# A change to a kernel

A Trainium2 kernel in raw Bass. Each change is traced through the code before it is run; then its result is given, and at the end why.

## The inputs

From the reference program:

~~~python
kernel_name = 'mk_vit_tower_d1_tok_img512_r4_0a3ec5'
~~~

The reference program's inputs, by name, type and shape:

~~~text
x: float32 [64, 3, 224, 224]
L0_tok_w: float32 [128, 768]
L0_tok_b: float32 [128]
L0_attn_Wq: float32 [512, 128]
L0_attn_Wkv: float32 [1024, 128]
L0_attn_Wo: float32 [128, 512]
L0_ffn_router_w: float32 [11, 128]
L0_ffn_W1: float32 [6, 128, 341]
L0_ffn_b1: float32 [6, 341]
L0_ffn_W2: float32 [6, 341, 128]
L0_ffn_b2: float32 [6, 128]
~~~

## The kernel

This version passes the check below. Parts that the changes do not touch are left out, as marked.

~~~python
import concourse.bass as bass
from concourse import mybir
from contextlib import ExitStack
P = 128
F32 = mybir.dt.float32
F32R = mybir.dt.float32r
U32 = mybir.dt.uint32
I32 = mybir.dt.int32
ALU = mybir.AluOpType
ACT = mybir.ActivationFunctionType
AX = mybir.AxisListType
IMAGES, CHANNELS, SIDE, PATCH = 64, 3, 224, 16
GRID = SIDE // PATCH
PLACES = GRID * GRID
D = 128
K_PATCH = CHANNELS * PATCH * PATCH
KT = K_PATCH // P
ROWS8 = P // PATCH
HEADS, DH = 8, 64
PAIRS = HEADS // 2
EXPERTS, FF, PARTS = 6, 341, 11
FT = -(-EXPERTS * FF // P)
FPAD = FT * P
FEW = EXPERTS // 2
FT_FEW = -(-FEW * FF // P)
EPS = 1e-5
MASKED = -1000000.0
TILES = PLACES * IMAGES // P
HALF_W = GRID // 2
CHUNKS = TILES // HALF_W
BODY = 2 * HALF_W
AHEAD = 3
PACK = AHEAD + 1
BEHIND = 2
START = BEHIND + 1
TURNS = (TILES - PACK - START) // BODY
HALVES = 2
SUMS = GRID - 1
IPAIRS = IMAGES // 2
PT = 2 * PLACES
HP = PLACES // 2
class Tile:
    def __init__(self, turn, k):
        self.turn, self.k = turn, k
    def plus(self, d):
        return Tile(self.turn, self.k + d)
    def count(self, per, extra):
        return self.turn * (per * BODY) + (per * self.k + extra)
    def looped(self):
        return not isinstance(self.turn, int)
    def real(self):
        return self.looped() or 0 <= self.k < TILES
def norms(n):
    first, second = n.plus(AHEAD).real(), n.plus(-1).real()
    return slice(0 if first else 1, 2 if second else 1)
def until(eng, sem, value):
    if not isinstance(value, int) or value > 0:
        eng.wait_ge(sem, value)
def steps(eng, step):
    for n in range(-PACK, START):
        step(Tile(0, n))
    with eng.Fori(0, TURNS) as turn:
        for n in range(START, START + BODY):
            step(Tile(turn, n))
    for n in range(START + TURNS * BODY, TILES + BEHIND):
        step(Tile(0, n))
class Pair:
    def __init__(self, turn, k):
        self.turn, self.k = turn, k
    def plus(self, d):
        return Pair(self.turn, self.k + d)
    def count(self, per, extra):
        return self.turn * (2 * per) + (per * self.k + extra)
    def number(self):
        return self.k if isinstance(self.turn, int) else None
    def first(self):
        return self.number() == 0
    def last(self):
        return self.number() == IPAIRS - 1
def pairs(eng, pair):
    for k in range(2):
        pair(Pair(0, k))
    with eng.Fori(0, (IPAIRS - 4) // 2) as turn:
        for k in range(2, 4):
            pair(Pair(turn, k))
    for k in range(IPAIRS - 2, IPAIRS):
        pair(Pair(0, k))
def build(nc, x, tok_w, tok_b, wq, wkv, wo, router_w, w1, b1, w2, b2, part_w, out):
    h1_dram = nc.dram_tensor("h1_dram", (IMAGES, PLACES, D), F32, kind="Internal").ap()
    ctx = ExitStack()
    with ctx:
        def sb(name, shape, dt=F32, at=ctx):
            return at.enter_context(nc.sbuf_tensor(name, shape, dt))
        def sem(name):
            return ctx.enter_context(nc.semaphore(name))
        z2T = sb("z2T", [P, IMAGES, PLACES])
        w1_raw = sb("w1_raw", [P, FPAD])
        w2_raw = sb("w2_raw", [P, FT, D])
# ... lines 99 to 101 left out
        b2_sb = sb("b2_sb", [EXPERTS, D])
# ... lines 103 to 106 left out
        onehot = sb("onehot", [EXPERTS, FPAD])
# ... lines 108 to 150 left out
        w1_hi = sb("w1_hi", [P, FPAD], F32R, at=two)
        w1_lo = sb("w1_lo", [P, FPAD], F32R, at=two)
        w2_hi = sb("w2_hi", [P, FT, D], F32R, at=two)
# ... lines 154 to 158 left out
        ew = sb("ew", [EXPERTS, IMAGES], at=two)
        ew_unit = sb("ew_unit", [P, FT, IMAGES], at=two)
        b2w = sb("b2w", [P, IMAGES], at=two)
# ... lines 162 to 165 left out
        zp_hi = sb("zp_hi", [P, 2, PT], F32R, at=two)
# ... lines 167 to 174 left out
        bank = [ctx.enter_context(nc.psum_tensor(f"bank{i}", [P, 512], F32)) for i in range(8)]
# ... lines 176 to 178 left out
        tw_in, bias_in, attn_w_in, mlp_w_in = sem("tw_in"), sem("bias_in"), sem("attn_w_in"), sem("mlp_w_in")
# ... lines 180 to 182 left out
        packed = sem("packed")
# ... lines 184 to 195 left out
        pT_ready, pT_done, pv_ready, h1_done = sem("pT_ready"), sem("pT_done"), sem("pv_ready"), sem("h1_done")
        h1_saved = [sem("h1_saved0"), sem("h1_saved1")]
        z2_ready, z2T_ready, z2T_done = sem("z2_ready"), sem("z2T_ready"), sem("z2T_done")
        route_vec, route_pe, route_act, route_pool = \
            sem("route_vec"), sem("route_pe"), sem("route_act"), sem("route_pool")
        w_hi_done, w_lo_done = sem("w_hi_done"), sem("w_lo_done")
        row_summed, second_gate, unit_weights_done = sem("row_summed"), sem("second_gate"), sem("unit_weights_done")
        zp_hi_done, zp_ready = sem("zp_hi_done"), sem("zp_ready")
        up_ready, gelu_done, gw_hi_done, gw_ready, down_done = \
            sem("up_ready"), sem("gelu_done"), sem("gw_hi_done"), sem("gw_ready"), sem("down_done")
# ... lines 206 to 210 left out
        def load_x(eng, r, half):
            for a in range(2):
                src = x[:, :, bass.ds((2 * r + a) * PATCH, PATCH), half * HALF_W * PATCH:(half + 1) * HALF_W * PATCH]
                src = src.rearrange("b c y w -> b c y w")
                for c in range(CHANNELS):
                    eng.dma_start(xbuf[a * IMAGES:(a + 1) * IMAGES, half, c * PATCH:(c + 1) * PATCH, :],
                                  src[:, c, :, :]).then_inc(x_in[half], 16)
        X_DMAS = 2 * CHANNELS * 16
        def by_use(eng, mlp):
            eng.wait_ge(late_known, 1)
            used = eng.value_load(late_used[0:1, 0:1], min_val=0, max_val=1)
            with eng.If(used < 1):
                mlp(FT_FEW)
            with eng.Else():
                mlp(FT)
        @block.sync
        def _(sp):
# ... lines 228 to 234 left out
            rest = EXPERTS * FF - full
            sp.dma_start(w1_raw[:, 0:EXPERTS * FF].rearrange("p (e f) -> p e f", e=EXPERTS),
                          w1.rearrange("e d f -> d e f")).then_inc(mlp_w_in, 16)
            w2_rows = w2.rearrange("e f d -> (e f) d")
            sp.dma_start(w2_raw[:, 0:FT - 1, :], w2_rows[0:full, :].rearrange("(t p) d -> p t d", p=P)).then_inc(mlp_w_in, 16)
            sp.dma_start(w2_raw[0:rest, FT - 1, :], w2_rows[full:full + rest, :]).then_inc(mlp_w_in, 16)
            b1_flat = b1.rearrange("e f -> (e f)")
            sp.dma_start(b1_rows[0:FT - 1, :], b1_flat[0:full].rearrange("(t p) -> t p", p=P)).then_inc(mlp_w_in, 16)
            sp.dma_start(b1_rows[FT - 1:FT, 0:rest], b1_flat[full:full + rest].rearrange("(o p) -> o p", o=1)).then_inc(mlp_w_in, 16)
            sp.dma_start(b2_sb[:, :], b2).then_inc(mlp_w_in, 16)
            sp.dma_start(router_sb[:, :], router_w).then_inc(mlp_w_in, 16)
            sp.dma_start(part_sb[:, :], part_w).then_inc(mlp_w_in, 16)
            def save_h1(m):
                sp.wait_ge(h1_done, m.count(1, 1))
                r2 = m.k // GRID * 2
                w = m.k % GRID
                for a in range(2):
                    place = m.turn * (2 * GRID) + ((r2 + a) * GRID + w)
                    sp.dma_start(h1_dram[:, bass.ds(place, 1), :].rearrange("b o d -> b (o d)"),
                                 h1[a * IMAGES:(a + 1) * IMAGES, m.k % 2, :]).then_inc(h1_saved[m.k % 2], 16)
            def step(n):
                m = n.plus(AHEAD)
                if m.real() and m.k % HALF_W == HALF_W - 1 and (m.looped() or m.k + BODY < TILES):
                    sp.wait_ge(packed, m.count(2, 2))
                    load_x(sp, m.turn + (m.k // BODY + 1), m.k // HALF_W % 2)
                if n.plus(-1).real():
                    save_h1(n.plus(-1))
            steps(sp, step)
            for k in range(2):
                sp.wait_ge(h1_saved[k], 32 * TILES // 2)
            def load_h1(j):
                if j.number() not in (0, 1):
                    sp.wait_ge(o_done, j.count(1, -1))
                for b in range(2):
                    img = j.count(2, b)
                    sp.dma_start(h1_in[:, j.k % 2, 2 * b:2 * b + 2, :],
                                 h1_dram[bass.ds(img, 1), :, :].rearrange("o (p a) d -> (o p) a d", a=2)
                                 ).then_inc(h1_loaded[j.k % 2], 16)
            def save(j):
                sp.wait_ge(o_done, j.count(1, 1))
                for b in range(2):
                    img = j.count(2, b)
                    sp.dma_start(out[bass.ds(img, 1), :, :].rearrange("o (p a) d -> (o p) a d", a=2),
                                 o_sb[:, j.k % 2, 2 * b:2 * b + 2, :]).then_inc(o_saved[j.k % 2], 16)
            def pair(j):
                load_h1(j)
                if not j.first():
                    save(j.plus(-1))
                if j.last():
                    save(j)
# ... lines 285 to 288 left out
        def _(pool):
# ... lines 290 to 292 left out
            pool.memset(b1_rows[:, :], 0.0).then_inc(zeroed, 1)
            pool.memset(w1_raw[:, EXPERTS * FF:FPAD], 0.0).then_inc(zeroed, 1)
            pool.memset(w2_raw[:, FT - 1, :], 0.0).then_inc(zeroed, 1)
            pool.wait_ge(zeroed, 5)
            pool.affine_select(out=ident[:, :], in_=ident[:, :], compare_op=ALU.not_equal, fill=1.0,
# ... lines 298 to 303 left out
            pool.wait_ge(consts, 4)
            pool.memset(onehot[:, :], 1.0).then_inc(route_pool, 1)
            pool.iota(places[:, :], pattern=[[1, PARTS]], base=0, channel_multiplier=0,
                      allow_small_or_imprecise_dtypes=True).then_inc(route_pool, 1)
            pool.wait_ge(route_pool, 2)
            pool.affine_select(out=onehot[:, :], in_=onehot[:, :], compare_op=ALU.is_ge, fill=0.0, base=0,
                               pattern=[[1, FPAD]], channel_multiplier=-FF).then_inc(route_pool, 1)
            pool.wait_ge(route_pool, 3)
            pool.affine_select(out=onehot[:, :], in_=onehot[:, :], compare_op=ALU.is_ge, fill=0.0, base=FF - 1,
                               pattern=[[-1, FPAD]], channel_multiplier=FF).then_inc(route_pool, 1)
            pool.memset(late_expert[:, :], 1.0).then_inc(route_pool, 1)
            pool.wait_ge(route_pool, 5)
            pool.affine_select(out=late_expert[:, :], in_=late_expert[:, :], compare_op=ALU.is_ge, fill=0.0,
                               base=-FEW, pattern=[[0, 1]], channel_multiplier=1).then_inc(route_pool, 1)
            def step(n):
                b = n.k % 2
                if n.real():
                    pool.wait_ge(max_done, n.count(1, 1))
                    pool.tensor_tensor(sm[:, b, :, :], sm[:, b, :, :],
                                       smax[:, b, :].unsqueeze(2).to_broadcast([P, HEADS, IMAGES]),
                                       ALU.subtract).then_inc(shifted, 1)
                if n.real():
                    pool.wait_ge(inv_done, n.count(1, 1))
                    pool.tensor_tensor(pe_[:, b, :, :], pe_[:, b, :, :],
                                       sinv[:, b, :].unsqueeze(2).to_broadcast([P, HEADS, IMAGES]),
                                       ALU.mult).then_inc(p_ready, 1)
            steps(pool, step)
            pool.wait_ge(z2T_done, TILES)
            for k in range(2):
                pool.wait_ge(h1_saved[k], 32 * TILES // 2)
            pool.wait_ge(w_hi_done, 1)
            pool.tensor_tensor(w1_lo[:, :], w1_raw[:, :], w1_hi[:, :].bitcast(F32), ALU.subtract).then_inc(w_lo_done, 1)
            pool.wait_ge(w_hi_done, 2)
            pool.tensor_tensor(w2_lo[:, :, :], w2_raw[:, :, :], w2_hi[:, :, :].bitcast(F32), ALU.subtract).then_inc(w_lo_done, 1)
            def mlp(tiles):
                def weigh(j, t):
                    pool.wait_ge(gelu_done, j.count(tiles, t + 1))
                    if not (j.first() and t < 4):
                        pool.wait_ge(down_done, j.count(tiles, t - 3))
                    if t == 0:
                        pool.wait_ge(ewp_ready, j.count(1, 1))
                    pool.tensor_tensor(gw_hi[:, t % 4, :].rearrange("p (b s) -> p b s", b=2),
                                       g[:, t % 4, :].rearrange("p (b s) -> p b s", b=2),
                                       ewp[:, j.k % 2, t, :].unsqueeze(2).to_broadcast([P, 2, PLACES]),
                                       ALU.mult).then_inc(gw_hi_done, 1)
                def pair(j):
                    for t in range(tiles):
                        weigh(j, t)
                pairs(pool, pair)
            by_use(pool, mlp)
        @block.scalar
        def _(act):
            act.dma_start(tw_raw[:, :], tok_w).then_inc(tw_in, 16)
            act.dma_start(tok_bias[:, :], tok_b.partition_broadcast(P)).then_inc(bias_in, 16)
            nc.scalar.preload_act_table_set("natural_log_exp_and_others")
            for i in range(2):
                act.wait_ge(prep_pe, i + 1)
                act.activation(twT[:, 3 * i:3 * i + 3, :], bank[i][:, 0:3 * P].rearrange("p (k e) -> p k e", e=D),
                               ACT.Copy).then_inc(prep_ev, 1)
            for q in range(2):
                act.wait_ge(prep_pe, 4 + q)
                act.activation(qk_hi[:, q, :, :], bank[4 + q][:, :].rearrange("p (k e) -> p k e", e=D),
                               ACT.Copy, scale=DH ** -0.5).then_inc(prep_hi, 1)
            def guess_rstd(n):
                w = norms(n)
                act.wait_ge(moments_done, n.count(1, AHEAD + 1))
                act.activation(lnv[:, w, :], moments[:, w, 1:2], ACT.Ln, bias=eps[:, 0:1]).then_inc(log_done, 1)
                act.wait_ge(log_done, n.count(1, AHEAD + 1))
                act.activation(guess[:, w, :], lnv[:, w, :], ACT.Exp, scale=-0.5).then_inc(guess_done, 1)
            def take_x(m, h):
                act.wait_ge(xT_ready, m.count(2, h + 1))
                until(act, proj_ready, m.count(1, 0))
                act.activation(xT[:, h, :, :], xT_ps[h][:, 0:3 * P].rearrange("p (k t) -> p k t", t=P),
                               ACT.Copy).then_inc(xT_done, 1)
            def take_vw(n, a):
                act.wait_ge(vw_ready, n.count(2, a + 1))
                if a == 0:
                    until(act, pv_ready, n.count(1, -1))
                act.activation(vw[:, n.k % 2, a, :, :], wide[a][:, :].rearrange("p (t f) -> p t f", f=D),
                               ACT.Copy).then_inc(vw_done, 1)
            def take_kq(m, i):
                act.wait_ge(kq_ready, m.count(2, i + 1))
                if i == 0:
                    until(act, s_ready, m.count(1, 0))
                act.activation(kq[:, 2 * i:2 * i + 2, :, :],
                               wide[i % 2][:, :].rearrange("p (h a t) -> p h a t", a=2, t=P),
                               ACT.Copy).then_inc(kq_done, 1)
            act.wait_ge(consts, 1)
            def step(n):
                emb, nrm, key, prev, last = n.plus(AHEAD), n.plus(2), n.plus(1), n.plus(-1), n.plus(-BEHIND)
                pair_due = n.k % 2 == 1 and key.real()
                norm_due = nrm.real() or last.real()
                if norm_due and n.k % 2 == 0:
                    guess_rstd(n.plus(-1))
                if emb.real():
                    take_x(emb, 0)
                if emb.real() and n.k % 2 == 0:
                    take_x(emb, 1)
                if norm_due and n.k % 2 == 1:
                    guess_rstd(n.plus(-1))
                if n.real():
                    take_vw(n, 0)
                if emb.real() and n.k % 2 == 1:
                    take_x(emb, 1)
                if nrm.real():
                    act.wait_ge(zT_ready, nrm.count(1, 1))
                    act.activation(zT_hi[:, nrm.k % 2, :], y_ps[:, 0:P], ACT.Copy)
                    act.activation(zT[:, nrm.k % HALF_W, :], y_ps[:, 0:P], ACT.Copy).then_inc(zT_done, 1)
                if prev.real():
                    act.wait_ge(pT_ready, prev.count(1, 1))
                    act.activation(pT[:, :, :], t_ps[:, :].rearrange("p (t q) -> p t q", q=P), ACT.Copy).then_inc(pT_done, 1)
                if n.real():
                    act.wait_ge(shifted, n.count(1, 1))
                    act.activation(pe_[:, n.k % 2, :, :], sm[:, n.k % 2, :, :], ACT.Exp).then_inc(exp_done, 1)
                    take_vw(n, 1)
                if pair_due:
                    for i in range(PAIRS):
                        take_kq(key, i)
                if last.real():
                    act.wait_ge(z2T_ready, last.count(1, 1))
                    w0 = last.turn * (2 * GRID) + (last.k // GRID * 2 * GRID + last.k % GRID)
                    for a in range(2):
                        act.activation(z2T[:, :, bass.ds(w0 + a * GRID, 1)].rearrange("p b o -> p (b o)"),
                                       h_ps[:, a * IMAGES:(a + 1) * IMAGES], ACT.Copy).then_inc(z2T_done, 1)
            steps(act, step)
            act.wait_ge(mlp_w_in, 8 * 16)
            act.wait_ge(p_ready, TILES)
            act.wait_ge(h1_saved[0], 32 * TILES // 2)
            act.wait_ge(h1_saved[1], 32 * TILES // 2)
            act.activation(w1_hi[:, :], w1_raw[:, :], ACT.Copy).then_inc(w_hi_done, 1)
            act.activation(w2_hi[:, :, :], w2_raw[:, :, :], ACT.Copy).then_inc(w_hi_done, 1)
            act.wait_ge(route_vec, 3)
            act.activation(gate[:, 1, 0:PARTS], gate[:, 0, 0:PARTS], ACT.Exp, bias=gate[:, 2, 8:9]).then_inc(route_act, 1)
            def mlp(tiles):
                def gelu(j, t):
                    act.wait_ge(up_ready, j.count(tiles, t + 1))
                    if not (j.first() and t < 4):
                        act.wait_ge(gw_ready, j.count(tiles, t - 3))
                    act.activation(g[:, t % 4, :], bank[t % 4][:, 0:PT], ACT.Gelu,
                                   bias=b1_col[:, t:t + 1]).then_inc(gelu_done, 1)
                def split_z(j):
                    until(act, up_ready, j.count(tiles, -tiles))
                    act.activation(zp_hi[:, j.k % 2, :],
                                   z2T[:, bass.ds(j.count(2, 0), 2), :].rearrange("p b t -> p (b t)"),
                                   ACT.Copy).then_inc(zp_hi_done, 1)
                def take_y(j):
                    act.wait_ge(down_done, j.count(tiles, tiles))
                    if not j.first():
                        act.wait_ge(o_ready, j.count(1, 0))
                    for b in range(2):
                        act.activation(yT[:, j.k % 2, b * PLACES:(b + 1) * PLACES],
                                       bank[4 + j.k % 2][:, b * PLACES:(b + 1) * PLACES], ACT.Identity,
                                       bias=b2p[:, j.k % 2, b:b + 1]).then_inc(yT_done, 1)
                def pair(j):
                    for t in range(tiles):
                        gelu(j, t)
                        if t == 1 and not j.last():
                            split_z(j.plus(1))
                        if t == 3 and not j.first():
                            take_y(j.plus(-1))
                    if j.last():
                        take_y(j)
                pairs(act, pair)
            act.activation(zp_hi[:, 0, :], z2T[:, 0:2, :].rearrange("p b t -> p (b t)"), ACT.Copy).then_inc(zp_hi_done, 1)
            act.wait_ge(prep_ev, 9)
            by_use(act, mlp)
        @block.tensor
        def _(pe):
            def mm3(o, a_hi, a_lo, b_hi, b_lo, start, stop):
                pe.matmul(o, a_hi, b_hi, start=start, stop=False)
                pe.matmul(o, a_lo, b_hi, start=False, stop=False)
                return pe.matmul(o, a_hi, b_lo, start=False, stop=stop)
            pe.wait_ge(consts, 4)
            pe.wait_ge(tw_in, 16)
            for i in range(2):
                for k in range(3):
                    mm = pe.transpose(bank[i][:, k * P:(k + 1) * P], tw_raw[:, (3 * i + k) * P:(3 * i + k + 1) * P], ident[:, :])
                mm.then_inc(prep_pe, 1)
            pe.wait_ge(attn_w_in, 4 * 16)
            for t in range(PAIRS):
                mm = pe.transpose(bank[2][:, t * P:(t + 1) * P], wo_raw[:, t * P:(t + 1) * P], ident[:, :])
            mm.then_inc(prep_pe, 1)
            for q in range(2):
                for t in range(PAIRS):
                    r = slice(q * DH, (q + 1) * DH)
                    mm = pe.matmul(bank[4 + q][:, t * P:(t + 1) * P], wk_raw[r, t, :], wq_raw[r, t, :], start=True, stop=True)
                mm.then_inc(prep_pe, 1)
            pe.wait_ge(prep_ev, 5)
            for q in range(2):
                for t in range(PAIRS):
                    r = slice(q * DH, (q + 1) * DH)
                    mm = pe.matmul(bank[6 + q][:, t * P:(t + 1) * P], wv_raw[r, t, :], woT[r, t, :], start=True, stop=True)
                mm.then_inc(prep_pe, 1)
            pe.wait_ge(prep_ev, 7)
            def turn_x(m, h):
                pe.wait_ge(packed, m.count(2, h + 1))
                until(pe, xT_done, m.count(2, h - 1))
                for k in range(3):
                    row = (3 * h + k) * ROWS8
                    mm = pe.transpose(xT_ps[h][:, k * P:(k + 1) * P],
                                      patch[:, m.k % 2, row:row + ROWS8, :].rearrange("p r c -> p (r c)"), ident[:, :])
                mm.then_inc(xT_ready, 1)
            def project(m, h):
                pe.wait_ge(xT_done, m.count(2, h + 1))
                if h == 0:
                    until(pe, h0_done, m.count(1, 0))
                    until(pe, z2T_done, m.count(2, -2 * 5))
                for k in range(h * KT // 2, (h + 1) * KT // 2):
                    mm = pe.matmul(h_ps[:, 0:D], xT[:, h, k % 3, :], twT[:, k, :], start=(k == 0), stop=(k == KT - 1))
                if h == 1:
                    mm.then_inc(proj_ready, 1)
            def turn_z(m):
                pe.wait_ge(z_ready, m.count(1, 1))
                until(pe, h1_done, m.count(1, -3))
                pe.transpose(y_ps[:, 0:P], z[:, m.k % 2, :], ident[:, :]).then_inc(zT_ready, 1)
            def keys(m, i):
                if i == 0:
                    pe.wait_ge(zT_lo_done, m.count(1, 2))
                if i < 2:
                    if m.looped() or m.k > 0:
                        pe.wait_ge(vw_done, m.count(2, i - 1))
                else:
                    pe.wait_ge(kq_done, m.count(2, i - 1))
                for q in range(2):
                    mm = mm3(wide[i % 2][:, q * 2 * P:(q + 1) * 2 * P], qk_hi[:, q, i, :], qk_lo[:, q, i, :],
                             zT_hi[:, :, :].rearrange("p a t -> p (a t)"), zT_lo[:, :, :].rearrange("p a t -> p (a t)"),
                             True, True)
                mm.then_inc(kq_ready, 1)
            def values(n, a):
                if n.k % 2 == 0:
                    pe.wait_ge(kq_done, n.count(2, a + 3))
                else:
                    pe.wait_ge(vw_done, n.count(2, a - 1))
                lhs = zT[:, n.k % HALF_W, a * IMAGES:(a + 1) * IMAGES]
                for q in range(2):
                    mm = pe.matmul(wide[a][q * IMAGES:(q + 1) * IMAGES, :], lhs, vo[:, q, :, :], start=True, stop=True)
                mm.then_inc(vw_ready, 1)
            def scores(n):
                pe.wait_ge(kq_done, n.count(2, 4 - n.k % 2 * 2))
                until(pe, masked, n.count(1, 0))
                for a in range(2):
                    t = slice(a * IMAGES, (a + 1) * IMAGES)
                    mm = pe.matmul(s_ps[t, :], zT[:, n.k % HALF_W, t], kq[:, :, n.k % 2, t], start=True, stop=True)
                mm.then_inc(s_ready, 1)
            def turn_p(m):
                pe.wait_ge(p_ready, m.count(1, 1))
                until(pe, pT_done, m.count(1, 0))
                for t in range(PAIRS):
                    mm = pe.transpose(t_ps[:, t * P:(t + 1) * P], pe_[:, m.k % 2, 2 * t:2 * t + 2, :].rearrange("p h k -> p (h k)"), ident[:, :])
                mm.then_inc(pT_ready, 1)
            def mix(m, h):
                if h == 0:
                    pe.wait_ge(pT_done, m.count(1, 1))
                    pe.wait_ge(vw_done, m.count(2, 2))
                    until(pe, h1_done, m.count(1, 0))
                    pe.wait_ge(zT_done, m.count(1, 4) if m.looped() else min(m.k + 4, TILES))
                for t in range(h * PAIRS // 2, (h + 1) * PAIRS // 2):
                    for a in range(2):
                        s = slice(a * IMAGES, (a + 1) * IMAGES)
                        mm = pe.matmul(y_ps[s, 0:D], pT[:, t, s], vw[:, m.k % 2, a, t, :],
                                       start=(t == 0), stop=(t == PAIRS - 1))
                if h == 1:
                    mm.then_inc(pv_ready, 1)
            def turn_z2(m):
                pe.wait_ge(z2_ready, m.count(1, 1))
                h0_seen = m.count(1, 6) if m.looped() else min(m.k + 6, TILES)
                pe.wait_ge(h0_done, h0_seen)
                pe.transpose(h_ps[:, 0:P], z2[:, m.k % 2, :], ident[:, :]).then_inc(z2T_ready, 1)
            def step(n):
                emb, nrm, key, prev, last = n.plus(AHEAD), n.plus(2), n.plus(1), n.plus(-1), n.plus(-BEHIND)
                if emb.real():
                    turn_x(emb, 0)
                if emb.real() and n.k % 2 == 0:
                    turn_x(emb, 1)
                if n.real():
                    scores(n)
                    values(n, 0)
                if emb.real() and n.k % 2 == 1:
                    turn_x(emb, 1)
                if n.real():
                    values(n, 1)
                if prev.real():
                    turn_p(prev)
                if nrm.real():
                    turn_z(nrm)
                if emb.real():
                    project(emb, 0)
                if emb.real():
                    project(emb, 1)
                pair_due = n.k % 2 == 1 and key.real()
                if pair_due:
                    keys(key, 0)
                if prev.real():
                    mix(prev, 0)
                if pair_due:
                    keys(key, 1)
                if prev.real():
                    mix(prev, 1)
                if pair_due:
                    keys(key, 2)
                    keys(key, 3)
                if last.real():
                    turn_z2(last)
            steps(pe, step)
            pe.wait_ge(mlp_w_in, 8 * 16)
            pe.wait_ge(vw_done, 2 * TILES)
            pe.transpose(bank[3][:, 0:FT], b1_rows[:, :], ident[0:FT, 0:FT])
            pe.transpose(bank[3][:, 64:64 + PARTS], router_sb[:, :], ident[0:PARTS, 0:PARTS]).then_inc(prep_pe, 1)
            pe.wait_ge(prep_ev, 9)
            pe.wait_ge(route_vec, 1)
            pe.wait_ge(z2T_done, 2 * TILES)
            pe.matmul(bank[6][0:IMAGES, 0:PARTS], zsum[:, :], routerT[:, :], start=True, stop=True).then_inc(route_pe, 1)
            pe.wait_ge(route_vec, 13)
            pe.transpose(bank[6][0:PARTS, 0:IMAGES], gate[:, 7, 0:PARTS], ident[0:IMAGES, 0:IMAGES]).then_inc(route_pe, 1)
            pe.wait_ge(route_vec, 14)
            pe.matmul(bank[6][0:EXPERTS, 0:IMAGES], part_sb[:, :], gateT[:, :], start=True, stop=True).then_inc(route_pe, 1)
            pe.wait_ge(route_vec, 16)
            pe.wait_ge(route_pool, 6)
            pe.matmul(bank[7][0:1, 0:IMAGES], late_expert[:, :], ew[:, :], start=True, stop=True).then_inc(route_pe, 1)
            def mlp(tiles):
                def up(j, t):
                    if t == 0:
                        pe.wait_ge(zp_ready, j.count(1, 1))
                    if not (j.first() and t < 4):
                        pe.wait_ge(gelu_done, j.count(tiles, t - 3))
                    f = slice(t * P, (t + 1) * P)
                    mm3(bank[t % 4][:, 0:PT], w1_hi[:, f], w1_lo[:, f], zp_hi[:, j.k % 2, :], zp_lo[:, j.k % 2, :],
                        True, True).then_inc(up_ready, 1)
                def down(j, t):
                    pe.wait_ge(gw_ready, j.count(tiles, t + 1))
                    if t == 0 and j.number() not in (0, 1):
                        pe.wait_ge(yT_done, j.count(2, -2))
                    mm = mm3(bank[4 + j.k % 2][:, 0:PT], w2_hi[:, t, :], w2_lo[:, t, :], gw_hi[:, t % 4, :],
                             gw_lo[:, t % 4, :], t == 0, t == tiles - 1)
                    mm.then_inc(down_done, 1)
                    return mm
                def turn_y(j):
                    pe.wait_ge(yT_done, j.count(2, 2))
                    if not j.first():
                        pe.wait_ge(o_done, j.count(1, 0))
                    for b in range(2):
                        for a in range(2):
                            c = 2 * b + a
                            mm = pe.transpose(bank[6][0:HP, c * D:(c + 1) * D],
                                              yT[:, j.k % 2, b * PLACES + a:(b + 1) * PLACES:2], ident[:, :])
                    mm.then_inc(o_ready, 1)
                lead = 3
                for t in range(lead):
                    up(Pair(0, 0), t)
                for t in range(tiles):
                    mm = pe.matmul(bank[4 + t // 8][:, t % 8 * IMAGES:(t % 8 + 1) * IMAGES],
                                   onehot[:, t * P:(t + 1) * P], ew[:, :], start=True, stop=True)
                pe.matmul(bank[6][:, 0:IMAGES], b2_sb[:, :], ew[:, :], start=True, stop=True).then_inc(route_pe, 1)
                pe.wait_ge(w_lo_done, 2)
                def pair(j):
                    for t in range(tiles):
                        if t + lead < tiles:
                            up(j, t + lead)
                        elif not j.last():
                            up(j.plus(1), t + lead - tiles)
                        down(j, t)
                        if t == 5 and not j.first():
                            turn_y(j.plus(-1))
                    if j.last():
                        turn_y(j)
                pairs(pe, pair)
            pe.wait_ge(w_lo_done, 1)
            by_use(pe, mlp)
        @block.vector
        def _(dve):
            dve.wait_ge(prep_pe, 3)
            dve.tensor_copy(woT[:, :, :], bank[2][:, :].rearrange("p (t f) -> p t f", f=D)).then_inc(prep_ev, 1)
            for q in range(2):
                dve.wait_ge(prep_hi, 1 + q)
                dve.scalar_tensor_tensor(out=qk_lo[:, q, :, :], in0=bank[4 + q][:, :].rearrange("p (k e) -> p k e", e=D),
                                         scalar=DH ** -0.5, in1=qk_hi[:, q, :, :].bitcast(F32), op0=ALU.mult,
                                         op1=ALU.subtract).then_inc(prep_ev, 1)
            for q in range(2):
                dve.wait_ge(prep_pe, 6 + q)
                dve.tensor_copy(vo[:, q, :, :], bank[6 + q][:, :].rearrange("p (t f) -> p t f", f=D)).then_inc(prep_ev, 1)
            dve.wait_ge(bias_in, 16)
            dve.wait_ge(consts, 4)
            def newton_step(n):
                w = norms(n)
                y = guess[:, w, :]
                dve.wait_ge(guess_done, n.count(1, AHEAD + 1))
                dve.scalar_tensor_tensor(out=newt[:, w, 0, :], in0=moments[:, w, 1:2], scalar=EPS, in1=y,
                                         op0=ALU.add, op1=ALU.mult).then_inc(newton, 1)
                dve.wait_ge(newton, n.count(3, 3 * AHEAD + 1))
                dve.scalar_tensor_tensor(out=newt[:, w, 1, :], in0=newt[:, w, 0, :], scalar=-0.5, in1=y,
                                         op0=ALU.mult, op1=ALU.mult).then_inc(newton, 1)
# ... lines 695 to 698 left out
            def norm_apply(which, src, dst, done):
                dve.tensor_scalar(dst, src, moments[:, which, 0:1], rstd[:, which, 0:1], ALU.subtract, ALU.mult).then_inc(done, 1)
            def pack(m, h):
                c, w = m.k // HALF_W % 2, m.k % HALF_W
                rows = slice(h * CHANNELS * PATCH // 2, (h + 1) * CHANNELS * PATCH // 2)
                if h == 0:
                    if w == 0:
                        dve.wait_ge(x_in[c], m.turn * X_DMAS + X_DMAS * (m.k // BODY + 1))
                    until(dve, xT_ready, m.count(2, -2))
                dve.tensor_copy(patch[:, m.k % 2, rows, :], xbuf[:, c, rows, w * PATCH:(w + 1) * PATCH]).then_inc(packed, 1)
            def finish_norms(n):
                nrm, last = n.plus(AHEAD - 1), n.plus(-BEHIND)
                if nrm.real() or last.real():
                    newton_step(n.plus(-1))
                if nrm.real():
                    norm_apply(0, h0[:, nrm.k % HALF_W, :], z[:, nrm.k % 2, :], z_ready)
                if last.real():
                    norm_apply(1, h1[:, last.k % 2, :], z2[:, last.k % 2, :], z2_ready)
            def step(n):
                emb, nrm, prev, last = n.plus(AHEAD), n.plus(AHEAD - 1), n.plus(-1), n.plus(-BEHIND)
                b = n.k % 2
                if n.k % 2 == 0:
                    finish_norms(n)
                if n.real():
                    dve.wait_ge(s_ready, n.count(1, 1))
                    until(dve, exp_done, n.count(1, -1))
                    dve.tensor_tensor(sm[:, b, :, :], s_ps[:, :].rearrange("p (h k) -> p h k", k=IMAGES),
                                      mask[:, :, :], ALU.min).then_inc(masked, 1)
                    dve.wait_ge(masked, n.count(1, 1))
                    dve.tensor_reduce(smax[:, b, :], sm[:, b, :, :], AX.X, ALU.max).then_inc(max_done, 1)
                if n.k % 2 == 1:
                    finish_norms(n)
                if nrm.real():
                    dve.wait_ge(zT_done, nrm.count(1, 1))
                    dve.tensor_tensor(zT_lo[:, nrm.k % 2, :], zT[:, nrm.k % HALF_W, :],
                                      zT_hi[:, nrm.k % 2, :].bitcast(F32), ALU.subtract).then_inc(zT_lo_done, 1)
                if n.plus(PACK).real():
                    pack(n.plus(PACK), 0)
                if emb.real():
                    dve.wait_ge(proj_ready, emb.count(1, 1))
                    dve.tensor_tensor(h0[:, emb.k % HALF_W, :], h_ps[:, 0:D], tok_bias[:, :], ALU.add).then_inc(h0_done, 1)
                if n.real():
                    dve.wait_ge(exp_done, n.count(1, 1))
                    dve.tensor_reduce(ssum[:, b, :], pe_[:, b, :, :], AX.X, ALU.add).then_inc(sum_done, 1)
                    dve.wait_ge(sum_done, n.count(1, 1))
                    dve.reciprocal(sinv[:, b, :], ssum[:, b, :]).then_inc(inv_done, 1)
                if emb.real():
                    dve.wait_ge(h0_done, emb.count(1, 1))
                    dve.bn_stats(stats[:, 0, :], h0[:, emb.k % HALF_W, :]).then_inc(stats_done[0], 1)
                if prev.real():
                    dve.wait_ge(pv_ready, prev.count(1, 1))
                    until(dve, h1_saved[prev.k % 2], prev.turn * (16 * BODY) + 32 * (prev.k // 2))
                    dve.tensor_tensor(h1[:, prev.k % 2, :], y_ps[:, 0:D], h0[:, prev.k % HALF_W, :], ALU.add).then_inc(h1_done, 1)
                    dve.wait_ge(h1_done, prev.count(1, 1))
                    dve.bn_stats(stats[:, 1, :], h1[:, prev.k % 2, :]).then_inc(stats_done[1], 1)
                if emb.real():
                    dve.wait_ge(stats_done[0], emb.count(1, 1))
                if prev.real():
                    dve.wait_ge(stats_done[1], prev.count(1, 1))
                if n.plus(PACK).real():
                    pack(n.plus(PACK), 1)
                for which, tile in ((0, emb), (1, prev)):
                    if tile.real():
                        mom = dve.bn_aggr(moments[:, which, :], stats[:, which, :])
                if emb.real() or prev.real():
                    mom.then_inc(moments_done, 1)
            def sum_row(c):
                span = slice(c * GRID, PLACES if c == SUMS - 1 else (c + 1) * GRID)
                return dve.tensor_reduce(zpart[:, :, c], z2T[:, :, span], AX.X, ALU.add)
            def step_and_sum(n):
                step(n)
                c = n.k - START - TURNS * BODY
                if not n.looped() and 0 <= c < SUMS - 1:
                    dve.wait_ge(z2T_done, 2 * BODY * (c // 2 + 1))
                    sum_row(c).then_inc(row_summed, 1)
            steps(dve, step_and_sum)
            rv = [0]
            def link(ins):
                rv[0] += 1
                ins.then_inc(route_vec, 1)
            dve.wait_ge(prep_pe, 8)
            dve.tensor_copy(b1_col[:, :], bank[3][:, 0:FT]).then_inc(prep_ev, 1)
            dve.tensor_copy(routerT[:, :], bank[3][:, 64:64 + PARTS]).then_inc(prep_ev, 1)
            dve.wait_ge(z2T_done, 2 * TILES)
            dve.wait_ge(p_ready, TILES)
            dve.wait_ge(h1_saved[0], 32 * TILES // 2)
            dve.wait_ge(h1_saved[1], 32 * TILES // 2)
            sum_row(SUMS - 1).then_inc(row_summed, 1)
            dve.wait_ge(row_summed, SUMS)
            link(dve.tensor_reduce(zsum[:, :], zpart[:, :, :], AX.X, ALU.add))
            dve.wait_ge(route_pe, 1)
            link(dve.tensor_scalar(gate[:, 0, 0:PARTS], bank[6][0:IMAGES, 0:PARTS], 1.0 / PLACES, None, ALU.mult))
            dve.wait_ge(route_vec, 2)
            link(dve.tensor_reduce(gate[:, 2, 8:9], gate[:, 0, 0:PARTS], AX.X, ALU.max, negate=True))
            dve.wait_ge(route_act, 1)
            link(dve.tensor_reduce(gate[:, 2, 9:10], gate[:, 1, 0:PARTS], AX.X, ALU.add))
# ... lines 795 to 815 left out
            link(dve.tensor_scalar(gate[:, 7, 0:PARTS], gate[:, 7, 0:PARTS], gate[:, 2, 12:13], None, ALU.mult))
            dve.wait_ge(route_pe, 2)
            link(dve.tensor_copy(gateT[:, :], bank[6][0:PARTS, 0:IMAGES]))
            dve.wait_ge(route_pe, 3)
            link(dve.tensor_copy(ew_raw[:, :], bank[6][0:EXPERTS, 0:IMAGES]))
            dve.wait_ge(route_vec, 15)
            link(dve.scalar_tensor_tensor(out=ew[:, :], in0=ew_raw[:, :], scalar=1e-6, in1=ew_raw[:, :],
                                          op0=ALU.is_gt, op1=ALU.mult))
            dve.wait_ge(route_pe, 4)
            dve.tensor_reduce(late_w[:, 0:1], bank[7][0:1, 0:IMAGES], AX.X, ALU.add).then_inc(late_vec, 1)
            dve.wait_ge(late_vec, 1)
            dve.tensor_scalar(late_used[:, :], late_w[:, 0:1], 0.0, None, ALU.is_gt).then_inc(late_known, 1)
            def weights_of(j, tiles):
                img = j.count(2, 0)
                dve.tensor_copy(b2p[:, j.k % 2, :], b2w[:, bass.ds(img, 2)])
                dve.tensor_copy(ewp[:, j.k % 2, 0:tiles, :], ew_unit[:, 0:tiles, bass.ds(img, 2)]).then_inc(ewp_ready, 1)
            def split_z(j):
                b = j.k % 2
                src = z2T[:, bass.ds(j.count(2, 0), 2), :].rearrange("p b t -> p (b t)")
                dve.wait_ge(zp_hi_done, j.count(1, 1))
                dve.tensor_tensor(zp_lo[:, b, :], src, zp_hi[:, b, :].bitcast(F32), ALU.subtract).then_inc(zp_ready, 1)
            def add_h1(j):
                dve.wait_ge(o_ready, j.count(1, 1))
                k = j.k // 2
                dve.wait_ge(h1_loaded[j.k % 2], j.turn * 32 + 32 * (k + 1))
                until(dve, o_saved[j.k % 2], j.turn * 32 + 32 * k)
                dve.tensor_tensor(o_sb[:, j.k % 2, :, :], bank[6][0:HP, :].rearrange("p (c d) -> p c d", d=D),
                                  h1_in[:, j.k % 2, :, :], ALU.add).then_inc(o_done, 1)
            def mlp(tiles):
                def weigh(j, t):
                    dve.wait_ge(gw_hi_done, j.count(tiles, t + 1))
                    if not (j.first() and t < 4):
                        dve.wait_ge(down_done, j.count(tiles, t - 3))
                    if t == 0:
                        dve.wait_ge(ewp_ready, j.count(1, 1))
                    for b in range(2):
                        s = slice(b * PLACES, (b + 1) * PLACES)
                        lo = dve.scalar_tensor_tensor(out=gw_lo[:, t % 4, s], in0=g[:, t % 4, s],
                                                      scalar=ewp[:, j.k % 2, t, b:b + 1],
                                                      in1=gw_hi[:, t % 4, s].bitcast(F32), op0=ALU.mult,
                                                      op1=ALU.subtract)
                    lo.then_inc(gw_ready, 1)
                def pair(j):
                    for t in range(tiles):
                        weigh(j, t)
                        if t == 2 and not j.last():
                            split_z(j.plus(1))
                        if t == 4 and not j.last():
                            weights_of(j.plus(1), tiles)
                        if t == 7 and not j.first():
                            add_h1(j.plus(-1))
                    if j.last():
                        add_h1(j)
                split_z(Pair(0, 0))
                dve.wait_ge(route_pe, 5)
                dve.tensor_copy(b2w[:, :], bank[6][:, 0:IMAGES])
                for i in range(tiles // 8):
                    ws = dve.tensor_copy(ew_unit[:, 8 * i:8 * i + 8, :],
                                         bank[4 + i][:, :].rearrange("p (t b) -> p t b", b=IMAGES))
                ws.then_inc(unit_weights_done, 1)
                dve.wait_ge(unit_weights_done, 1)
                weights_of(Pair(0, 0), tiles)
                pairs(dve, pair)
            by_use(dve, mlp)
_INS = ['x', 'L0_tok_w', 'L0_tok_b', 'L0_attn_Wq', 'L0_attn_Wkv', 'L0_attn_Wo', 'L0_ffn_router_w', 'L0_ffn_W1',
        'L0_ffn_b1', 'L0_ffn_W2', 'L0_ffn_b2']
_PARTITIONS = [(6,), (5, 1), (4, 2), (4, 1, 1), (3, 3), (3, 2, 1), (3, 1, 1, 1), (2, 2, 2), (2, 2, 1, 1),
               (2, 1, 1, 1, 1), (1, 1, 1, 1, 1, 1)]
def kernel(**inputs):
    import numpy as _np
    import concourse.bacc as _bacc
    from concourse import mybir as _mybir
    from concourse.bass_utils import run_bass_kernel_spmd as _run
    nc = _bacc.Bacc("TRN2", target_bir_lowering=False, num_devices=1)
    arrays, args = {}, []
    for name in _INS:
        a = _np.ascontiguousarray(inputs[name])
        arrays[f"in_{name}"] = a
        args.append(nc.dram_tensor(f"in_{name}", a.shape, _mybir.dt.from_np(a.dtype), kind="ExternalInput").ap())
    table = _np.zeros((PARTS, EXPERTS), dtype=_np.float32)
    for i, parts in enumerate(_PARTITIONS):
        for e, n in enumerate(parts):
            table[i, e] = n / 6
    arrays["in_part_w"] = table
    args.append(nc.dram_tensor("in_part_w", table.shape, F32, kind="ExternalInput").ap())
    out = nc.dram_tensor("out_0", (IMAGES, PLACES, D), F32, kind="ExternalOutput").ap()
    build(nc, *args, out)
    r = _run(nc, [arrays], core_ids=[0])
    return r.results[0]["out_0"]
~~~

## The check

Each version is built for the chip and then run in the instruction-level simulator with its race detector on. The run must end, and the outputs must be finite and agree with the reference within bounds. A version can fail by a data race, a semaphore race, a deadlock, NaN or inf, wrong values, a read of memory that it has not written, or a refusal by the build. The simulator fills memory that was never written with NaN and refuses most reads of bytes that still belong to an earlier tile. The race detector takes semaphore waits and drains, with what follows from them, as order. Queue order serves between TensorE's matmuls and transposes, except in the row-tile case below; on another engine it does not order a compute instruction's write after an earlier compute instruction's read, whatever the distance. It also counts as data races, when nothing orders them, two engines on one PSUM bank and 32-partition quadrant, reads included; two matmuls from different row tiles of one tiling mode into one bank and quadrant; and two Pool instructions in which different Q7 cores both read or both write the same 16 partitions, the cores being counted from each operand's start partition. A wait on an engine's compute instruction covers its earlier compute instructions. Most reads of SBUF or PSUM bytes last written under another tensor's name are refused, padding included.

## Change 1, to the kernel above

~~~diff
--- before.py
+++ after.py
@@ -328,13 +328,13 @@
                                        sinv[:, b, :].unsqueeze(2).to_broadcast([P, HEADS, IMAGES]),
                                        ALU.mult).then_inc(p_ready, 1)
             steps(pool, step)
-            pool.wait_ge(z2T_done, TILES)
-            for k in range(2):
-                pool.wait_ge(h1_saved[k], 32 * TILES // 2)
             pool.wait_ge(w_hi_done, 1)
             pool.tensor_tensor(w1_lo[:, :], w1_raw[:, :], w1_hi[:, :].bitcast(F32), ALU.subtract).then_inc(w_lo_done, 1)
             pool.wait_ge(w_hi_done, 2)
             pool.tensor_tensor(w2_lo[:, :, :], w2_raw[:, :, :], w2_hi[:, :, :].bitcast(F32), ALU.subtract).then_inc(w_lo_done, 1)
+            pool.wait_ge(z2T_done, TILES)
+            for k in range(2):
+                pool.wait_ge(h1_saved[k], 32 * TILES // 2)
             def mlp(tiles):
                 def weigh(j, t):
                     pool.wait_ge(gelu_done, j.count(tiles, t + 1))
@@ -425,13 +425,20 @@
                     for a in range(2):
                         act.activation(z2T[:, :, bass.ds(w0 + a * GRID, 1)].rearrange("p b o -> p (b o)"),
                                        h_ps[:, a * IMAGES:(a + 1) * IMAGES], ACT.Copy).then_inc(z2T_done, 1)
-            steps(act, step)
-            act.wait_ge(mlp_w_in, 8 * 16)
+            def step_and_split(n):
+                step(n)
+                if not n.looped() and n.k == TILES - 3:
+                    act.wait_ge(mlp_w_in, 8 * 16)
+                    act.wait_ge(packed, 2 * TILES)
+                    act.activation(w1_hi[:, :], w1_raw[:, :], ACT.Copy).then_inc(w_hi_done, 1)
+                if not n.looped() and n.k == TILES - 2:
+                    act.activation(w2_hi[:, :, :], w2_raw[:, :, :], ACT.Copy).then_inc(w_hi_done, 1)
+            steps(act, step_and_split)
             act.wait_ge(p_ready, TILES)
             act.wait_ge(h1_saved[0], 32 * TILES // 2)
             act.wait_ge(h1_saved[1], 32 * TILES // 2)
-            act.activation(w1_hi[:, :], w1_raw[:, :], ACT.Copy).then_inc(w_hi_done, 1)
-            act.activation(w2_hi[:, :, :], w2_raw[:, :, :], ACT.Copy).then_inc(w_hi_done, 1)
+            act.wait_ge(z2T_done, 2 * TILES)
+            act.activation(zp_hi[:, 0, :], z2T[:, 0:2, :].rearrange("p b t -> p (b t)"), ACT.Copy).then_inc(zp_hi_done, 1)
             act.wait_ge(route_vec, 3)
             act.activation(gate[:, 1, 0:PARTS], gate[:, 0, 0:PARTS], ACT.Exp, bias=gate[:, 2, 8:9]).then_inc(route_act, 1)
             def mlp(tiles):
@@ -464,7 +471,6 @@
                     if j.last():
                         take_y(j)
                 pairs(act, pair)
-            act.activation(zp_hi[:, 0, :], z2T[:, 0:2, :].rearrange("p b t -> p (b t)"), ACT.Copy).then_inc(zp_hi_done, 1)
             act.wait_ge(prep_ev, 9)
             by_use(act, mlp)
         @block.tensor
@@ -620,6 +626,14 @@
             pe.wait_ge(route_vec, 16)
             pe.wait_ge(route_pool, 6)
             pe.matmul(bank[7][0:1, 0:IMAGES], late_expert[:, :], ew[:, :], start=True, stop=True).then_inc(route_pe, 1)
+            def unit_weights(first, end):
+                for t in range(first, end):
+                    mm = pe.matmul(bank[4 + t // 8][:, t % 8 * IMAGES:(t % 8 + 1) * IMAGES],
+                                   onehot[:, t * P:(t + 1) * P], ew[:, :], start=True, stop=True)
+                return mm
+            unit_weights(0, FT_FEW)
+            pe.matmul(bank[6][:, 0:IMAGES], b2_sb[:, :], ew[:, :], start=True, stop=True).then_inc(route_pe, 1)
+            pe.wait_ge(w_lo_done, 1)
             def mlp(tiles):
                 def up(j, t):
                     if t == 0:
@@ -650,10 +664,8 @@
                 lead = 3
                 for t in range(lead):
                     up(Pair(0, 0), t)
-                for t in range(tiles):
-                    mm = pe.matmul(bank[4 + t // 8][:, t % 8 * IMAGES:(t % 8 + 1) * IMAGES],
-                                   onehot[:, t * P:(t + 1) * P], ew[:, :], start=True, stop=True)
-                pe.matmul(bank[6][:, 0:IMAGES], b2_sb[:, :], ew[:, :], start=True, stop=True).then_inc(route_pe, 1)
+                if tiles > FT_FEW:
+                    unit_weights(FT_FEW, tiles).then_inc(route_pe, 1)
                 pe.wait_ge(w_lo_done, 2)
                 def pair(j):
                     for t in range(tiles):
@@ -667,7 +679,6 @@
                     if j.last():
                         turn_y(j)
                 pairs(pe, pair)
-            pe.wait_ge(w_lo_done, 1)
             by_use(pe, mlp)
         @block.vector
         def _(dve):
@@ -866,16 +877,19 @@
                             add_h1(j.plus(-1))
                     if j.last():
                         add_h1(j)
-                split_z(Pair(0, 0))
-                dve.wait_ge(route_pe, 5)
-                dve.tensor_copy(b2w[:, :], bank[6][:, 0:IMAGES])
-                for i in range(tiles // 8):
-                    ws = dve.tensor_copy(ew_unit[:, 8 * i:8 * i + 8, :],
-                                         bank[4 + i][:, :].rearrange("p (t b) -> p t b", b=IMAGES))
-                ws.then_inc(unit_weights_done, 1)
-                dve.wait_ge(unit_weights_done, 1)
+                if tiles > FT_FEW:
+                    take_unit_weights(1, 6)
+                dve.wait_ge(unit_weights_done, tiles // FT_FEW)
                 weights_of(Pair(0, 0), tiles)
                 pairs(dve, pair)
+            def take_unit_weights(i, computed):
+                dve.wait_ge(route_pe, computed)
+                dve.tensor_copy(ew_unit[:, 8 * i:8 * i + 8, :],
+                                bank[4 + i][:, :].rearrange("p (t b) -> p t b", b=IMAGES)).then_inc(unit_weights_done, 1)
+            split_z(Pair(0, 0))
+            dve.wait_ge(route_pe, 5)
+            dve.tensor_copy(b2w[:, :], bank[6][:, 0:IMAGES])
+            take_unit_weights(0, 5)
             by_use(dve, mlp)
 _INS = ['x', 'L0_tok_w', 'L0_tok_b', 'L0_attn_Wq', 'L0_attn_Wkv', 'L0_attn_Wo', 'L0_ffn_router_w', 'L0_ffn_W1',
         'L0_ffn_b1', 'L0_ffn_W2', 'L0_ffn_b2']
~~~

### Trace

1. The diff in order.
   - Pool: the waits on `z2T_done` and `h1_saved` move from before the `w1_lo`/`w2_lo` subtractions to after them.
   - ACT: `w1_hi` and `w2_hi` copies move into the step sequence after tiles 95 and 96, with waits on `mlp_w_in` and `packed`. The first `zp_hi` copy moves ahead of the gate `Exp`, behind a new `z2T_done` wait.
   - PE: `unit_weights(0, FT_FEW)`, the `b2_sb` matmul and `wait_ge(w_lo_done, 1)` move or stand before `def mlp`. The second half of the unit weights stays in `mlp` with a sixth `route_pe` increment.
   - DVE: first `split_z`, the `b2w` copy and `take_unit_weights(0, 5)` move before `by_use`. The large branch adds `take_unit_weights(1, 6)`.

2. Constants. `TILES` = 196·64/128 = 98, `BODY` = 14, `TURNS` = 91//14 = 6. The static tail is n = 87..99. `FT` = ceil(2046/128) = 16, `FPAD` = 2048, `FT_FEW` = ceil(1023/128) = 8.

3. Do the new ACT copies run exactly once? The prologue has k = -4..2, the loop is excluded by `not n.looped()`, and 95 and 96 occur once each in the tail. `w_hi_done` therefore reaches 1 and then 2, all from ACT.

4. Can ACT hang on `packed` ≥ 196 after step 95? DVE packs tile n+4, so tile 97's second half comes in step 93. The `pack(97, 0)` guard needs `xT_ready` ≥ 192, which is tile 95's transposes in PE step 92. Those need `xT_done` from ACT steps no later than 92. DVE's `exp_done` and other waits in step 93 concern ACT work of steps up to 93. Every dependency points to earlier ACT work. `mlp_w_in` ≥ 128 is eight DMAs, issued by SP before its steps. No cycle.

5. Whose bytes do `w1_hi`, `w1_lo`, `w2_hi`, `w2_lo` cover? They are allocated `at=two`, a scope that appears to reuse first-phase space. Sizes per partition: 2048·4 = 8192 bytes for each, 32768 in all. `xbuf` is indexed as two halves, 48 rows and 112 columns of fp32: 2·48·112·4 = 43008 bytes. The four fit inside it if it opens the first scope. The allocation lines are left out, so the placement itself cannot be confirmed.

6. If they lie in `xbuf`, is the new wait enough? `xbuf` is read only by DVE's `pack`, and `packed` ≥ 196 covers every read. The DMA writes into `xbuf` were waited for by DVE through `x_in` before those reads. ACT orders its writes after both. Pool writes `w1_lo` after `w_hi_done` ≥ 1, and so inherits that order along with the `mlp_w_in` arrival. Pool's own memsets of the padding were waited for with `zeroed`. `w2_hi` follows the same ACT wait, and `w2_lo` waits for `w_hi_done` ≥ 2. Closed for that layout.

7. Do the waits removed from the front of Pool's block leave something else open? They now stand before `mlp`, so Pool's `gw_hi` writes still follow them and `gelu_done`. Only the two lo writes lose them, and step 6 covers those.

8. The moved `zp_hi` copy used to sit behind `route_vec` ≥ 3. Can its destination still be in first-phase use? `z2T_done` ≥ 196 covers all ACT work of the steps. The last z2 copy followed PE's last transpose, which follows all other PE step work. That transpose waited on `z2_ready` for tile 97, DVE's last first-phase arithmetic apart from the `z2T` row sums. `p_ready` ≥ 98 covers Pool's steps, and both `h1_saved` waits cover the `h1` stores. All first-phase users are ordered. DVE's row sums into `zpart` run before and after this, in a tensor live alongside the steps and not shared with `zp_hi` as far as the printed use shows. The source `z2T[:, 0:2, :]` was written by ACT itself, and the `z2T_done` wait closes that read-after-write.

9. PE's early unit weights: t = 0..7 writes `bank[4]` columns 0..511, reading `onehot` and `ew`. `route_vec` ≥ 16 gives `ew`. `route_pool` ≥ 6 gives the finished `onehot` (fourth increment). Is any reader left on bank 4? PE waited for `z2T_done` ≥ 196, covering ACT, and `route_vec` ≥ 16 covers DVE's steps. The Trainium skill's page on PSUM says that each `first_mm` clears bits, not data, over its bank and quadrants. Each of these column groups is a single matmul, so nothing accumulates and the packing is harmless.

10. `bank[6]` for `b2w`: DVE's last earlier read is the `ew_raw` copy, `route_vec` 15, which the wait for 16 covers. The `route_pe` count is then 5 (1 zsum, 2 gate transpose, 3 part, 4 late, 5 b2). It covers the eight bank 4 matmuls as earlier PE work.

11. Small branch: DVE waits for 5, copies `b2w`, copies `bank[4]` into `ew_unit[0:8]`, and `unit_weights_done` = 1. Its wait is 8//8 = 1. Large branch: PE's t = 8..15 writes `bank[5]` and raises `route_pe` to 6; DVE waits for 6, copies `ew_unit[8:16]`, count 2, and its wait is 16//8 = 2. Both waits also cover the earlier `b2w` copy that `weights_of` reads. All increments of either semaphore come from one engine. `take_unit_weights` is defined after `mlp` but before `by_use` calls it, so the name resolves.

12. Are banks 4, 5 and 6 overwritten while DVE still reads? `down(0, 0)` waits for `gw_ready` ≥ 1, an increment issued on DVE after those copies; the wait covers them. Pair 1's use of bank 5 comes later still. `turn_y` writes bank 6 after `yT_done`, downstream of the same `gw_ready`.

13. Deadlock across the new ordering: DVE before `by_use` needs `zp_hi_done` 1 (ACT, now early) and `route_pe` 5 (PE before its own `by_use`). PE before `by_use` needs `w_lo_done` 1, which needs only ACT step 95 and Pool's steps. Then `late_known` is already raised by DVE. In `mlp`, PE's `up(0, 0)` needs `zp_ready` 1, raised before DVE enters its branch. The `prep_ev` ≥ 9 wait remains before ACT's gelu. No loop is formed.

14. Data reaching PE: `up` reads `w1_hi`/`w1_lo` after `w_lo_done` ≥ 1, `down` reads the w2 parts after ≥ 2, and `zp_lo` is covered by `zp_ready`. Values and formulas are unchanged.

15. The riskiest access is the early ACT write of `w1_hi` over first-phase space. `act.wait_ge(packed, 2 * TILES)` closes it when the four weight tensors sit in `xbuf`, whose size holds them. The unseen layout is the remaining doubt. No printed line shows a fault, so the forecast is a pass.

Verdict before the run: it passes the check (chance of passing: 81 in 100).

### Result

The version passed the check.

## Why change 1 passed

A near version failed with a data race:

~~~text
RaceCondition: Single-core race (core 0)
READ(z2T) without proper synchronization with prior op WRITE(z2T) which is Activation instruction #1387, but this READ is only synchronized with Activation instructions through #1386.
Prior Instruction I-2405 : ACT Activation wait:S[z2T_ready]>=98 out=[dt.float32@z2T_set+181:[[12544, 128], [196, 64]]] in=[dt.float32@bank7_set:[[512, 128], [1, 64]], 0, 1, 0] func=ActivationFunctionType.Copy  update:S[z2T_done]++1
Current Instruction I-2410 : ACT Activation wait:S[h1_saved1]>=1568 out=[dt.float32r@zp_hi_set:[[784, 128], [1, 392]]] in=[dt.float32@z2T_set:[[12544, 128], [1, 392]], 0, 1, 0] func=ActivationFunctionType.Copy  update:S[zp_hi_done]++1
~~~

From that version to this one:

~~~diff
--- before.py
+++ after.py
@@ -438,4 +438,5 @@
             act.wait_ge(h1_saved[0], 32 * TILES // 2)
             act.wait_ge(h1_saved[1], 32 * TILES // 2)
+            act.wait_ge(z2T_done, 2 * TILES)
             act.activation(zp_hi[:, 0, :], z2T[:, 0:2, :].rearrange("p b t -> p (b t)"), ACT.Copy).then_inc(zp_hi_done, 1)
             act.wait_ge(route_vec, 3)
~~~

The version holds because the early copy into `zp_hi[:, 0, :]` waits for all of `z2T`.

It reads `z2T[:, 0:2, :]`, every place of the first two images. The ACT step code writes `z2T` with two copies per tile. For tile 97 the place offsets are 6·28 + 13 = 181 and 181 + 14 = 195. `act.wait_ge(z2T_done, 2 * TILES)` asks for 196, the count after both.

In the near version only that line is missing. Its message names the ACT write at `z2T_set+181` as unordered before the `zp_hi` read, whose last wait was `h1_saved1` at 1568. The waits on `p_ready` and `h1_saved` do not cover that write.

The rule comes from the message: the checker does not take issue order on ACT as ordering a read after an earlier write. The Trainium skill measures a similar stale same-engine read on VectorE, and on a ScalarE accumulator output. This exact pair on a chip was not run.

Before the change, the same copy stood behind `act.wait_ge(route_vec, 3)`. DVE raises `route_vec` only after its own `dve.wait_ge(z2T_done, 2 * TILES)`, so the order arrived through DVE. Moving the copy ahead of that wait lost it, and the new line restores it.

The trace in hindsight. The forecast was right. Step 8 decided it: it asked about the moved copy and closed the source read with the `z2T_done` wait, the line whose absence fails in the near version. Step 15 called the early `w1_hi` write the riskiest access; the near version's run shows only the `z2T` read failing. Steps 5, 6 and 15 rested on the left-out allocation, with `xbuf` opening the reused space as a guess, and step 8 on `zpart` not sharing space with `zp_hi`. The pass settles in the simulator that these early writes raise no reported race, not where the tensors lie.

To carry over. When a copy moves ahead of a semaphore wait, check whether that wait, through another engine, was what ordered the copy after its own engine's earlier writes of its source. If so, the copy needs a wait that covers the last of those writes, or an explicit drain.
